# A change to a kernel

A Trainium2 kernel in raw Bass. Each change is traced through the code before it is run; then its result is given, and at the end why.

## The inputs

The reference program's inputs, by name, type and shape:

~~~text
x: float32 [16, 100, 256]
ctx_1024: float32 [16, 361, 256]
L0_xattn_Wq: float32 [256, 256]
L0_xattn_bq: float32 [256]
L0_xattn_Wk: float32 [256, 256]
L0_xattn_bk: float32 [256]
L0_xattn_Wv: float32 [256, 256]
L0_xattn_bv: float32 [256]
L0_xattn_Wo: float32 [256, 256]
L0_xattn_bo: float32 [256]
L0_ffn_gate_w: float32 [32, 256]
L0_ffn_gate_bias: float32 [32]
L0_ffn_w_gate: float32 [32, 128, 256]
L0_ffn_w_up: float32 [32, 128, 256]
L0_ffn_w_down: float32 [32, 256, 128]
L0_ffn_sh_gate: float32 [256, 256]
L0_ffn_sh_up: float32 [256, 256]
L0_ffn_sh_down: float32 [256, 256]
~~~

## The kernel

This version passes the check below. Parts that the changes do not touch are left out, as marked.

~~~python
from contextlib import ExitStack
import concourse.bass as bass
from concourse import mybir
ALU = mybir.AluOpType
ACT = mybir.ActivationFunctionType
AX = mybir.AxisListType
F32 = mybir.dt.float32
F32R = mybir.dt.float32r
BF16 = mybir.dt.bfloat16
P = 128
D = 256
KC = D // P
NB = 16
S = 100
NG = 4
BG = NB // NG
TG = BG * S
T = NB * S
NH = 16
DH = D // NH
HC = NH // KC
QUADS = NH // 4
VW = DH + 2
VX = VW + DH
KQ_DMAS = HC + 1
NE = 32
NX = NE + 2
FI = 128
NGRP = 8
EPG = NE // NGRP
TOPG = 4
EPS = 1e-5
ROUTE_SCALE = 2.5
HALVES = 2
CPH = 2
STEPS = NX * CPH
CST = P + TG + NGRP * NGRP + BG
MASKED = -1e30
TAKEN = -3e38
RING = (4, 5, 5, 4)
def block_kernel(nc, x, ctx_t, w_attn, w_gate_t, col_bias, row_bias, gate_bias, w_exp, consts, out_t):
    comb = nc.dram_tensor("combine_rows", (NX, T), F32).ap()
    with ExitStack() as top:
        sem = lambda name: top.enter_context(nc.semaphore(name))
        keep = lambda name, shape, dt=F32: top.enter_context(nc.sbuf_tensor(name, shape, dt))
        ps = top.enter_context(nc.psum_tensor("ps", [P, 8, 512], F32))
        proj_part = ExitStack()
        tmp = lambda name, shape, dt=F32: proj_part.enter_context(nc.sbuf_tensor(name, shape, dt))
# ... lines 49 to 65 left out
        tmp = lambda name, shape, dt=F32: part.enter_context(nc.sbuf_tensor(name, shape, dt))
        cst = tmp("cst", [P, CST])
        ident = cst[:, 0:128]
        mask_f = cst[:, 128:128 + TG]
        earlier = cst[0:S, 528:592]
        minus_half = cst[0:S, 592:596]
        ident_b = tmp("ident_b", [S, S], BF16)
        mask_b = tmp("mask_b", [S, TG], BF16)
        wa = tmp("wa", [P, 4, KC, D])
        wa_hi = tmp("wa_hi", [P, 4, KC, D], F32R)
        wa_lo = tmp("wa_lo", [P, 4, KC, D], F32R)
        wg = tmp("wg", [P, KC, NE])
        wg_hi = tmp("wg_hi", [P, KC, NE], F32R)
        wg_lo = tmp("wg_lo", [P, KC, NE], F32R)
        cb_qk = tmp("cb_qk", [P, 2, KC])
        rb_vo = tmp("rb_vo", [S, 2, D])
        gb = tmp("gb", [S, NE])
        half_rows = tmp("half_rows", [2, T])
        q_all = tmp("q_all", [P, 2, KC, T], F32R)
        k_all = tmp("k_all", [P, 2, KC, T], F32R)
        q_hi_all, q_lo_all = q_all[:, 0], q_all[:, 1]
        k_hi_all, k_lo_all = k_all[:, 0], k_all[:, 1]
        v_all = tmp("v_all", [S, NB, D])
        pass_part = ExitStack()
        loop = lambda name, shape, dt=F32: pass_part.enter_context(nc.sbuf_tensor(name, shape, dt))
        k_blocks = loop("k_blocks", [P, 2, 2, KC, HC, S], F32R)
        q_now = loop("q_now", [P, 2, 2, KC, S], F32R)
        v_s = loop("v_s", [S, 2, NH, VX], F32R)
        pad_f = loop("pad_f", [S, 2, NH, 2])
        nm = loop("nm", [S, NH])
        nm_scaled = loop("nm_scaled", [S, NH])
        prob = loop("prob", [S, NH * S])
        pt_hi = loop("pt_hi", [S, 2, 4 * S], F32R)
        pt_lo = loop("pt_lo", [S, 2, 4 * S], F32R)
        rden = loop("rden", [S, NH])
        o_sum = loop("o_sum", [S, NH, DH])
        on = loop("on", [S, D])
        ot_hi = loop("ot_hi", [P, KC, S], F32R)
        ot_lo = loop("ot_lo", [P, KC, S], F32R)
        x_r = loop("x_r", [S, 4, D])
        x1 = loop("x1", [S, 2, D])
        h1 = loop("h1", [S, 2, D])
        st2 = loop("st2", [S, 6])
        mv2 = loop("mv2", [S, 2])
        ve2 = loop("ve2", [S, 1])
        rstd2 = loop("rstd2", [S, 1])
        pass_part.close()
        logit_t = tmp("logit_t", [NE, T])
        rt = tmp("rt", [S, 8, NB * NE])
        pair_max = tmp("pair_max", [S, NB * NGRP, 2])
        pair_min = tmp("pair_min", [S, NB * NGRP, 2])
# ... lines 117 to 120 left out
        wsum = tmp("wsum", [S, 2, NB])
        comb_t = tmp("comb_t", [NE, T])
        part.close()
        w_hi = keep("w_hi", [P, 2, 3 * D], F32R)
# ... lines 125 to 132 left out
        const_cast = sem("const_cast"); w_hi_ready = sem("w_hi_ready"); w_lo_ready = sem("w_lo_ready")
        v_pad = sem("v_pad"); blocks_zeroed = sem("blocks_zeroed"); half_ready = sem("half_ready"); half_out = sem("half_out")
        x_in = sem("x_in"); ctx_in = sem("ctx_in")
        st_done = sem("st_done"); mv_done = sem("mv_done"); var_ready = sem("var_ready")
# ... lines 137 to 143 left out
        xr_ready = sem("xr_ready"); v_hi_ready = sem("v_hi_ready"); v_lo_ready = sem("v_lo_ready")
        score_psum = sem("score_psum"); max_ready = sem("max_ready"); nm_ready = sem("nm_ready")
        prob_ready = sem("prob_ready")
        pt_psum = sem("pt_psum"); pt_hi_ready = sem("pt_hi_ready"); pt_lo_ready = sem("pt_lo_ready")
        pv_psum = sem("pv_psum"); o_read = sem("o_read"); on_ready = sem("on_ready")
        ot_psum = sem("ot_psum"); ot_hi_ready = sem("ot_hi_ready"); ot_lo_ready = sem("ot_lo_ready")
# ... lines 150 to 163 left out
        def wait_alone(eng, semaphore, value, met, met_value):
            value = value if isinstance(value, int) else eng.snap(eng.to_reg(value))
            eng.wait_ge(met, met_value)
            eng.wait_ge(semaphore, value)
        def each_batch(eng, work):
            work(0, 0, 0)
            with eng.Fori(0, NG - 1) as g:
                for i in range(1, 5):
                    work(4 * g + i, i % 4, g + i // 4)
            for B in range(NB - 3, NB):
                work(B, B % 4, B // 4)
        last_batch = lambda B: isinstance(B, int) and B == NB - 1
        batch_cols = lambda B: bass.ds(B * S, S)
        def attention_over(eng):
            eng.wait_ge(cmbt_ready, 2)
            eng.wait_ge(cmb_out, 16)
        @block.sync
        def _(sp):
            sp.dma_start(cst[:], consts).then_inc(const_in, 16)
            def loads(g):
                sp.dma_start(x_g[:], x[:, bass.ds(g * BG, BG), :]).then_inc(x_in, 16)
                sp.dma_start(ctx_f[:], ctx_t[:, :, bass.ds(g * TG, TG)]).then_inc(ctx_in, 16)
            sp.dma_start(wa[:], w_attn).then_inc(weight_in, 16)
            loads(0)
            sp.dma_start(wg[:], w_gate_t).then_inc(weight_in, 16)
            sp.dma_start(cb_qk[:], col_bias).then_inc(bias_in, 16)
            sp.dma_start(rb_vo[:], row_bias.rearrange("(o a) d -> o a d", o=1).to_broadcast([S, 2, D])).then_inc(bias_in, 16)
            sp.dma_start(gb[:], gate_bias.rearrange("(o e) -> o e", o=1).to_broadcast([S, NE])).then_inc(bias_in, 16)
            sp.wait_ge(half_ready, 1)
            sp.dma_start(comb[NE:NX, :], half_rows[:]).then_inc(half_out, 16)
            with sp.Fori(0, NG - 1) as g:
                wait_alone(sp, xn_ready, BG * g + BG, half_ready, 1)
                wait_alone(sp, ctx_lo_ready, g + 1, half_ready, 1)
                sp.wait_ge(ctx_hi_ready, g + 1)
                loads(g + 1)
            def batch_loads(B, j):
                s = j % 2
                for n in range(HC):
                    rows = slice(n * DH, (n + 1) * DH)
                    sp.dma_start(f(k_blocks[rows, s, :, :, n, :]), f(k_all[rows, :, :, batch_cols(B)])).then_inc(kq_in[s], 16)
                sp.dma_start(f(q_now[:, s]), f(q_all[:, :, :, batch_cols(B)])).then_inc(kq_in[s], 16)
            def residual_load(B, j):
                sp.dma_start(x_r[:, j:j + 1, :], x[:, bass.ds(B, 1), :]).then_inc(xr_in[j], 16)
            sp.wait_ge(blocks_zeroed, 2)
            for groups, batches in ((1, (0, 1)), (NG, ())):
                for ready in (k_hi_ready, k_lo_ready, q_hi_ready, q_lo_ready):
                    sp.wait_ge(ready, KC * groups)
                for B in batches:
                    batch_loads(B, B)
            residual_load(0, 0)
            def later_loads(B, j):
                wait_alone(sp, nm_ready, B - 1, half_ready, 1)
                batch_loads(B, j)
                residual_load(B - 1, (j - 1) % 4)
            with sp.Fori(0, NG - 1) as g:
                for i in range(2, 6):
                    later_loads(4 * g + i, i % 4)
            for B in range(NB - 2, NB):
                later_loads(B, B % 4)
            sp.wait_ge(x1_ready, NB - 4)
            residual_load(NB - 1, (NB - 1) % 4)
            def gate_up_load(e, slot):
                sp.dma_start(w_raw[:, slot, 0:2 * D],
                             w_exp[bass.ds(e, 1), :, 0:2 * D].rearrange("o p n -> p (o n)")).then_inc(wr_in[slot], 16)
            def down_load(e, slot):
                sp.dma_start(w_raw[:, slot, 2 * D:],
                             w_exp[bass.ds(e, 1), :, 2 * D:].rearrange("o p n -> p (o n)")).then_inc(wd_in[slot], 16)
            def combine_loads(h, e, slot):
                row = comb[bass.ds(e, 1), h * CPH * TG:(h + 1) * CPH * TG]
                sp.dma_start(cw[:, slot, :], row.to_broadcast([P, CPH * TG])).then_inc(cw_in[slot], 16)
            for slot in range(2):
                gate_up_load(slot, slot)
                down_load(slot, slot)
            sp.wait_ge(cmbt_ready, 2)
            sp.dma_start(comb[0:NE, :], comb_t[:]).then_inc(cmb_out, 16)
            sp.wait_ge(half_out, 16)
            sp.wait_ge(cmb_out, 16)
            for slot in range(2):
                combine_loads(0, slot, slot)
            def pair_loads(h, e):
                for slot in range(2):
                    E = h * NX + e + slot
                    wait_alone(sp, gu_lo, E - 1, half_ready, 1)
                    gate_up_load(e + slot, slot)
                    wait_alone(sp, dn_lo, E - 1, half_ready, 1)
                    down_load(e + slot, slot)
                    wait_alone(sp, weighted, CPH * (E - 1), half_ready, 1)
                    combine_loads(h, e + slot, slot)
            def output_stores(h):
                for c in range(CPH):
                    for m in range(KC):
                        sp.wait_ge(y_ready, (h * CPH + c) * KC + m + 1)
                        sp.dma_start(out_t[m * P:(m + 1) * P, (h * CPH + c) * TG:(h * CPH + c + 1) * TG],
                                     y_out[:, c * KC + m, :]).then_inc(y_stored, 16)
            with sp.Fori(1, NX // 2) as q:
                pair_loads(0, 2 * q)
            pair_loads(1, 0)
            output_stores(0)
            with sp.Fori(1, NX // 2) as q:
                pair_loads(1, 2 * q)
            output_stores(1)
            sp.wait_ge(y_stored, 16 * HALVES * 4)
        @block.gpsimd
        def _(pool):
            pool.memset(half_rows[:], 0.5).then_inc(half_ready, 1)
            pool.memset(pad_f[:, :, :, 0:1], 1.0).then_inc(v_pad, 1)
            pool.memset(pad_f[:, :, :, 1:2], 0.0).then_inc(v_pad, 1)
            pool.wait_ge(v_pad, 2)
            pool.tensor_copy(v_s[:, :, :, DH:VW], pad_f[:]).then_inc(v_pad, 1)
            pool.wait_ge(const_in, 16)
            pool.wait_ge(bias_in, 48)
            with pool.Fori(0, NG) as g:
                pool.wait_ge(ctx_hi_ready, g + 1)
                pool.tensor_tensor(ctx_lo[:], ctx_f[:], f(ctx_hi[:]), ALU.subtract).then_inc(ctx_lo_ready, 1)
                pool.wait_ge(var_ready, g + 1)
                pool.tensor_tensor(rstd[:], ve[:], minus_half, ALU.pow).then_inc(rstd_ready, 1)
            def v_low(B, s):
                pool.wait_ge(v_hi_ready, B + 1)
                pool.tensor_tensor(v_s[:, s, :, VW:VX], v_all[:, bass.ds(B, 1), :].rearrange("p o (h d) -> p (o h) d", d=DH),
                                   f(v_s[:, s, :, 0:DH]), ALU.subtract).then_inc(v_lo_ready, 1)
            def second_rstd(B):
                pool.wait_ge(var2_ready, B + 1)
                pool.tensor_tensor(rstd2[:], ve2[:], minus_half[:, 0:1], ALU.pow).then_inc(rstd2_ready, 1)
            def batch(B, j, turns):
                pool.wait_ge(xr_in[j], 16 * (turns + 1))
                pool.tensor_tensor(x_r[:, j, :], x_r[:, j, :], rb_vo[:, 1, :], ALU.add).then_inc(xr_ready, 1)
                if not (isinstance(B, int) and B == 0):
                    second_rstd(B - 1)
                if not last_batch(B):
                    v_low(B + 1, (j + 1) % 2)
            v_low(0, 0)
# ... lines 295 to 298 left out
            def weigh(N, s, E, new_expert):
                if new_expert:
                    pool.wait_ge(cw_in[(s // 2) % 2], 16 * E)
                pool.wait_ge(gated, N + 1)
                pool.tensor_tensor(act[:, s, :], act[:, s, :], cw[:, (s // 2) % 2, (s % 2) * TG:(s % 2 + 1) * TG],
                                   ALU.mult).then_inc(weighted, 1)
            with pool.Fori(0, HALVES * STEPS // 4) as p:
                for s in range(4):
                    weigh(4 * p + s, s, p + 1, s % 2 == 0)
        @block.scalar
        def _(a):
            a.wait_ge(const_in, 16)
            a.activation(ident_b[:], cst[0:S, 0:S], ACT.Copy).then_inc(const_cast, 1)
            a.activation(mask_b[:], mask_f[0:S, :], ACT.Copy).then_inc(const_cast, 1)
            def context(g):
                a.wait_ge(ctx_in, 16 * (g + 1))
                a.activation(ctx_hi[:], ctx_f[:], ACT.Copy).then_inc(ctx_hi_ready, 1)
            def projections(g):
                cols = bass.ds(g * TG, TG)
# ... lines 318 to 321 left out
                a.wait_ge(xt_psum, g + 1)
                a.activation(xt_hi[:], ps[:, 2:2 + KC, 0:TG], ACT.Copy).then_inc(xt_hi_ready, 1)
                if not (isinstance(g, int) and g == NG - 1):
                    a.wait_ge(v_psum, 2 * g + 2)
                    context(g + 1)
                for m in range(KC):
                    a.wait_ge(q_psum, KC * g + m + 1)
                    a.activation(q_hi_all[:, m, cols], ps[:, 6 + m, 0:TG], ACT.Identity,
                                 bias=cb_qk[:, 0, m:m + 1]).then_inc(q_hi_ready, 1)
            context(0)
            a.wait_ge(weight_in, 32)
            a.activation(wa_hi[:], wa[:], ACT.Copy).then_inc(w_hi_ready, 1)
            a.activation(wg_hi[:], wg[:], ACT.Copy).then_inc(w_hi_ready, 1)
            a.wait_ge(bias_in, 48)
            with a.Fori(0, NG - 1) as g:
                projections(g)
            projections(NG - 1)
            def v_high(B, s):
                a.activation(v_s[:, s, :, 0:DH], v_all[:, bass.ds(B, 1), :].rearrange("p o (h d) -> p (o h) d", d=DH),
                             ACT.Copy).then_inc(v_hi_ready, 1)
            def exps(B):
                a.wait_ge(nm_ready, B + 1)
                for h in range(NH):
                    a.activation(prob[:, h * S:(h + 1) * S], ps[0:S, h // 4, (h % 4) * S:(h % 4 + 1) * S], ACT.Exp,
                                 bias=nm_scaled[:, h:h + 1], scale=DH ** -0.5).then_inc(prob_ready, 1)
            def o_high(B):
                a.wait_ge(ot_psum, B + 1)
                a.activation(ot_hi[:], ps[:, 7, 8 * VX:8 * VX + KC * S].rearrange("p (k q) -> p k q", k=KC),
                             ACT.Copy).then_inc(ot_hi_ready, 1)
            def norm_out(B):
                a.wait_ge(ht_psum, B + 1)
                a.activation(h_hi_all[:, :, batch_cols(B)], ps[:, 5, 0:KC * S].rearrange("p (k q) -> p k q", k=KC),
                             ACT.Copy).then_inc(h_hi_ready, 1)
                a.activation(x1t_all[:, :, batch_cols(B)], ps[:, 5, KC * S:2 * KC * S].rearrange("p (k q) -> p k q", k=KC),
                             ACT.Copy).then_inc(x1t_ready, 1)
            def batch(B, j, turns):
                for b in range(QUADS):
                    a.wait_ge(pt_psum, QUADS * B + b + 1)
                    a.activation(pt_hi[:, b % 2, :], ps[0:S, RING[b], 0:TG], ACT.Copy).then_inc(pt_hi_ready, 1)
                    if b == 0 and not (isinstance(B, int) and B == 0):
                        o_high(B - 1)
                if not last_batch(B):
                    v_high(B + 1, (j + 1) % 2)
                    exps(B + 1)
                if not (isinstance(B, int) and B == 0):
                    norm_out(B - 1)
            a.wait_ge(v_ready, 2 * NG)
            v_high(0, 0)
            exps(0)
            each_batch(a, batch)
            o_high(NB - 1)
            norm_out(NB - 1)
            for c in range(NG):
                a.wait_ge(lt_psum, c + 1)
                a.activation(logit_t[:, c * TG:(c + 1) * TG], ps[0:NE, c, 0:TG], ACT.Copy).then_inc(lt_ready, 1)
            a.wait_ge(logit_psum, 1)
            a.activation(rt[:, 0, :], ps[0:S, 4, :], ACT.Tanh, scale=0.5).then_inc(tanh_ready, 1)
            for i in range(2):
                a.wait_ge(cmbt_psum, i + 1)
                a.activation(comb_t[:, 2 * i * TG:2 * (i + 1) * TG].rearrange("p (c t) -> p c t", c=2),
                             ps[0:NE, 2 * i:2 * i + 2, 0:TG], ACT.Copy).then_inc(cmbt_ready, 1)
            def split_gu(loaded, slot):
                a.wait_ge(wr_in[slot], 16 * loaded)
                a.activation(w_hi[:, slot, 0:2 * D], w_raw[:, slot, 0:2 * D], ACT.Copy).then_inc(gu_hi, 1)
            def split_dn(loaded, slot):
                a.wait_ge(wd_in[slot], 16 * loaded)
                a.activation(w_hi[:, slot, 2 * D:], w_raw[:, slot, 2 * D:], ACT.Copy).then_inc(dn_hi, 1)
            def lead(N, s, pair):
                a.wait_ge(gu_psum, N + 1)
                a.activation(act[:, s, :], ps[:, 4 + 2 * (s % 2), 0:TG], ACT.Tanh, scale=0.5).then_inc(tanh_e, 1)
            def split(N, s, pair):
                if s % 2 == 1:
                    split_dn(pair + 1, s // 2)
                elif not (isinstance(N, int) and N // 2 + 1 >= HALVES * NX):
                    split_gu(pair + 1 + s // 2, (s // 2 + 1) % 2)
            def lag(N, s):
                a.wait_ge(weighted, N + 1)
                a.activation(a_hi[:, s, :], act[:, s, :], ACT.Copy).then_inc(a_hi_ready, 1)
            attention_over(a)
            split_gu(1, 0)
# ... lines 402 to 417 left out
        def _(v):
# ... lines 419 to 421 left out
            def norm(g):
# ... lines 423 to 428 left out
                v.wait_ge(mv_done, BG * (g + 1))
                v.tensor_scalar(ve[:], mv[:, :, 1], EPS, None, ALU.add).then_inc(var_ready, 1)
                v.wait_ge(rstd_ready, g + 1)
                for j in range(BG):
                    v.tensor_scalar(xn[:, j, :], x_g[:, j, :], mv[:, j, 0:1], rstd[:, j:j + 1],
                                    ALU.subtract, ALU.mult).then_inc(xn_ready, 1)
            def projections(g):
                cols = bass.ds(g * TG, TG)
# ... lines 437 to 442 left out
                for i in range(2):
                    v.wait_ge(v_psum, 2 * g + i + 1)
                    v.tensor_tensor(v_all[:, bass.ds(g * BG + 2 * i, 2), :],
                                    ps[0:S, 4 + i, :].rearrange("p (b d) -> p b d", b=2),
                                    rb_vo[:, 0, :].unsqueeze(1).to_broadcast([S, 2, D]), ALU.add).then_inc(v_ready, 1)
                if not (isinstance(g, int) and g == NG - 1):
                    norm(g + 1)
                for m in range(KC):
                    v.wait_ge(q_hi_ready, KC * g + m + 1)
                    v.scalar_tensor_tensor(q_lo_all[:, m, cols], ps[:, 6 + m, 0:TG], cb_qk[:, 0, m:m + 1],
                                           f(q_hi_all[:, m, cols]), ALU.add, ALU.subtract).then_inc(q_lo_ready, 1)
            norm(0)
            v.wait_ge(w_hi_ready, 2)
            v.tensor_tensor(wa_lo[:], wa[:], f(wa_hi[:]), ALU.subtract).then_inc(w_lo_ready, 1)
            v.tensor_tensor(wg_lo[:], wg[:], f(wg_hi[:]), ALU.subtract).then_inc(w_lo_ready, 1)
            v.wait_ge(bias_in, 48)
            with v.Fori(0, NG - 1) as g:
                projections(g)
            projections(NG - 1)
            def maximum(B, i):
                v.wait_ge(score_psum, 2 * B + i + 1)
                v.tensor_reduce(nm[:, 8 * i:8 * i + 8].rearrange("p (r n) -> p r n", r=2),
                                ps[0:S, 2 * i:2 * i + 2, 0:TG].rearrange("p r (n k) -> p r n k", k=S), AX.X, ALU.max,
                                negate=True).then_inc(max_ready, 1)
            def scale_maximum(B):
                v.wait_ge(max_ready, 2 * B + 2)
                v.tensor_scalar(nm_scaled[:], nm[:], DH ** -0.5, None, ALU.mult).then_inc(nm_ready, 1)
            def low_part(B, b):
                v.wait_ge(pt_hi_ready, QUADS * B + b + 1)
                v.tensor_tensor(pt_lo[:, b % 2, :], ps[0:S, RING[b], 0:TG], f(pt_hi[:, b % 2, :]),
                                ALU.subtract).then_inc(pt_lo_ready, 1)
            def residual(B, j):
                v.wait_ge(xr_ready, B + 1)
                v.wait_ge(proj_psum, B + 1)
                v.tensor_tensor(x1[:, j % 2, :], ps[0:S, 4, 0:D], x_r[:, j, :], ALU.add).then_inc(x1_ready, 1)
            def norm_stats(B, j):
                wait_alone(v, x1_ready, B + 1, const_in, 16)
                v.bn_stats(st2[:], x1[:, j % 2, :]).then_inc(st2_done, 1)
                wait_alone(v, st2_done, B + 1, const_in, 16)
                v.bn_aggr(mv2[:], st2[:]).then_inc(mv2_done, 1)
                v.wait_ge(mv2_done, B + 1)
                v.tensor_scalar(ve2[:], mv2[:, 1:2], EPS, None, ALU.add).then_inc(var2_ready, 1)
            def normalise(B, j):
                v.wait_ge(rstd2_ready, B + 1)
                v.tensor_scalar(h1[:, j % 2, :], x1[:, j % 2, :], mv2[:, 0:1], rstd2[:], ALU.subtract,
                                ALU.mult).then_inc(h1_ready, 1)
            def rows_out(B):
                v.wait_ge(pv_psum, B + 1)
                o = ps[0:S, 6:8, 0:8 * VX].rearrange("p b (h d) -> p b h d", d=VX)
                by_bank = lambda ap: ap.rearrange("p (b h) d -> p b h d", b=2)
                v.tensor_copy(by_bank(o_sum[:]), o[:, :, :, VW:VX]).then_inc(o_read, 1)
                v.reciprocal(rden[:].rearrange("p (b h) -> p b h", b=2), o[:, :, :, DH]).then_inc(o_read, 1)
                v.wait_ge(o_read, 4 * B + 2)
                v.tensor_tensor(by_bank(o_sum[:]), by_bank(o_sum[:]), o[:, :, :, 0:DH], ALU.add).then_inc(o_read, 2)
                v.wait_ge(o_read, 4 * B + 4)
                v.tensor_tensor(on[:].rearrange("p (h d) -> p h d", d=DH), o_sum[:],
                                rden[:].unsqueeze(2).to_broadcast([S, NH, DH]), ALU.mult).then_inc(on_ready, 1)
            def o_low(B):
                v.wait_ge(ot_hi_ready, B + 1)
                v.tensor_tensor(ot_lo[:], ps[:, 7, 8 * VX:8 * VX + KC * S].rearrange("p (k q) -> p k q", k=KC), f(ot_hi[:]),
                                ALU.subtract).then_inc(ot_lo_ready, 1)
            def norm_low(B):
                v.wait_ge(x1t_ready, B + 1)
                v.tensor_tensor(h_lo_all[:, :, batch_cols(B)], ps[:, 5, 0:KC * S].rearrange("p (k q) -> p k q", k=KC),
                                f(h_hi_all[:, :, batch_cols(B)]), ALU.subtract).then_inc(h_lo_ready, 1)
            def batch(B, j, turns):
                first = isinstance(B, int) and B == 0
                more = not last_batch(B)
                low_part(B, 0)
                if more:
                    maximum(B + 1, 0)
                if not first:
                    o_low(B - 1)
                low_part(B, 1)
                if more:
                    maximum(B + 1, 1)
                    scale_maximum(B + 1)
                if not first:
                    residual(B - 1, (j - 1) % 4)
                low_part(B, 2)
                if not first:
                    norm_stats(B - 1, (j - 1) % 4)
                low_part(B, 3)
                if not first:
                    normalise(B - 1, (j - 1) % 4)
                rows_out(B)
                if not first:
                    norm_low(B - 1)
            v.sem_inc(h_lo_ready, 1)
            maximum(0, 0)
            maximum(0, 1)
            scale_maximum(0)
            each_batch(v, batch)
            o_low(NB - 1)
            residual(NB - 1, (NB - 1) % 4)
            norm_stats(NB - 1, (NB - 1) % 4)
            normalise(NB - 1, (NB - 1) % 4)
            norm_low(NB - 1)
            done = [0]
            def then(*instructions):
                for i in instructions:
                    i.then_inc(step, 1)
                done[0] += len(instructions)
                v.wait_ge(step, done[0])
            def route():
                R = lambda i: rt[:, i, :]
                by_group = lambda ap: ap.rearrange("p (n e) -> p n e", e=EPG)
                v.wait_ge(tanh_ready, 1)
                then(v.tensor_scalar(R(1), R(0), 0.5, 0.5, ALU.mult, ALU.add))
                then(v.tensor_tensor(R(2).rearrange("p (b e) -> p b e", e=NE), R(1).rearrange("p (b e) -> p b e", e=NE),
                                        gb[:].unsqueeze(1).to_broadcast([S, NB, NE]), ALU.add))
                pairs = R(2).rearrange("p (n t) -> p n t", t=2)
                then(v.tensor_tensor(pair_max[:].rearrange("p n t -> p (n t)"), pairs[:, :, 0], pairs[:, :, 1], ALU.max),
# ... lines 556 to 565 left out
                then(v.tensor_tensor(cmpa[:], other, own, ALU.is_gt), v.tensor_tensor(cmpb[:], other, own, ALU.is_equal))
                then(v.tensor_tensor(flat(cmpb[:]), flat(cmpb[:]), earlier.unsqueeze(1).to_broadcast([S, NB, NGRP * NGRP]), ALU.mult))
                then(v.tensor_tensor(cmpa[:], cmpa[:], cmpb[:], ALU.add))
                then(v.tensor_reduce(gs[:, 2, :].rearrange("p (b n) -> p b n", n=NGRP), cmpa[:], AX.X, ALU.add))
                then(v.tensor_scalar(gs[:, 3, :], gs[:, 2, :], float(TOPG), None, ALU.is_lt))
                then(v.tensor_tensor(by_group(R(3)), by_group(R(2)),
                                        gs[:, 3, :].unsqueeze(2).to_broadcast([S, NB * NGRP, EPG]), ALU.mult))
                part_of = lambda i, b: rt[:, i, b * NE:(b + 1) * NE]
                then(*[v.max(best[:, b, :], part_of(3, b)) for b in range(NB)])
                then(*[v.match_replace(part_of(4, b), best[:, b, :], part_of(3, b), TAKEN) for b in range(NB)])
                then(v.tensor_tensor(R(5), R(4), R(3), ALU.not_equal))
                then(v.tensor_tensor(R(6), R(5), R(1), ALU.mult))
                then(v.tensor_reduce(wsum[:, 0, :], R(6).rearrange("p (b e) -> p b e", e=NE), AX.X, ALU.add))
                then(v.tensor_scalar(wsum[:, 1, :], wsum[:, 0, :], 1e-20, None, ALU.add))
                then(v.reciprocal(wsum[:, 0, :], wsum[:, 1, :]))
                v.scalar_tensor_tensor(R(7).rearrange("p (b e) -> p b e", e=NE), R(6).rearrange("p (b e) -> p b e", e=NE),
                                       ROUTE_SCALE / 2, wsum[:, 0, :].unsqueeze(2).to_broadcast([S, NB, NE]),
                                       ALU.mult, ALU.mult).then_inc(cmb_ready, 1)
            route()
            def split_gu(count, slot):
                v.wait_ge(gu_hi, count)
                v.tensor_tensor(w_lo[:, slot, 0:2 * D], w_raw[:, slot, 0:2 * D], f(w_hi[:, slot, 0:2 * D]),
                                ALU.subtract).then_inc(gu_lo, 1)
            def lead(N, s):
                v.wait_ge(tanh_e, N + 1)
                v.scalar_tensor_tensor(act[:, s, :], act[:, s, :], 1.0, ps[:, 4 + 2 * (s % 2), 0:TG], ALU.add,
                                       ALU.mult).then_inc(opened, 1)
                v.wait_ge(opened, N + 1)
                v.tensor_tensor(act[:, s, :], act[:, s, :], ps[:, 5 + 2 * (s % 2), 0:TG], ALU.mult).then_inc(gated, 1)
            def split_at(pair, s, last=False):
                if s % 2 == 1:
                    slot = s // 2
                    v.wait_ge(dn_hi, 2 * pair + slot + 1)
                    v.tensor_tensor(w_lo[:, slot, 2 * D:], w_raw[:, slot, 2 * D:], f(w_hi[:, slot, 2 * D:]),
                                    ALU.subtract).then_inc(dn_lo, 1)
                elif not last:
                    split_gu(2 * pair + s // 2 + 2, (s // 2 + 1) % 2)
            def lag(N, s):
                v.wait_ge(a_hi_ready, N + 1)
                v.tensor_tensor(a_lo[:, s, :], act[:, s, :], f(a_hi[:, s, :]), ALU.subtract).then_inc(a_lo_ready, 1)
            def outputs(h):
                v.wait_ge(down_done, STEPS * (h + 1))
                for c in range(CPH):
                    for m in range(KC):
                        if h:
                            v.wait_ge(y_stored, 16 * (c * KC + m + 1))
                        v.tensor_tensor(y_out[:, c * KC + m, :], ps[:, c * KC + m, 0:TG],
                                        x1t_all[:, m, (h * CPH + c) * TG:(h * CPH + c + 1) * TG],
                                        ALU.add).then_inc(y_ready, 1)
# ... lines 615 to 628 left out
            for k in range(total - 4, total):
# ... lines 630 to 632 left out
                if k + 1 < total:
                    split_at((k + 1) // 4, (k + 1) % 4, last=(k + 1) // 2 + 1 >= HALVES * NX)
            outputs(1)
        @block.tensor
        def _(t):
            def product(out, pairs):
                n = 3 * len(pairs)
                i = 0
                for w_h, w_l, m_h, m_l in pairs:
                    for w, m in ((w_h, m_h), (w_h, m_l), (w_l, m_h)):
                        last = t.matmul(out, w, m, start=(i == 0), stop=(i == n - 1))
                        i += 1
                return last
            t.wait_ge(const_in, 16)
            t.wait_ge(const_cast, 2)
            t.wait_ge(w_lo_ready, 2)
            with t.Fori(0, NG) as g:
                t.wait_ge(ctx_hi_ready, g + 1)
                t.wait_ge(ctx_lo_ready, g + 1)
# ... lines 652 to 656 left out
                for k in range(KC):
                    for j in range(BG):
                        last = t.transpose(ps[:, 2 + k, j * S:(j + 1) * S], xn[:, j, k * P:(k + 1) * P], ident[0:S, 0:S])
                last.then_inc(xt_psum, 1)
                for j in range(BG):
# ... lines 662 to 674 left out
            def scores(B, j, b):
                s = j % 2
                m, n = b // 2, slice(4 * (b % 2), 4 * (b % 2) + 4)
                out = ps[0:S, b, 0:TG]
                t.matmul(out, ident_b[:], mask_b[:], start=True, stop=False, skip_group_check=True)
                for q_part, k_part in ((0, 0), (0, 1), (1, 0)):
                    last = t.matmul(out, q_now[:, s, q_part, m, :], k_blocks[:, s, k_part, m, n, :], start=False,
                                    stop=q_part == 1, skip_group_check=True)
                return last
            def half_scores(B, j, turns, i):
                if i == 0:
                    t.wait_ge(kq_in[j % 2], KQ_DMAS * 16 * (2 * turns + j // 2 + 1))
                for b in (2 * i, 2 * i + 1):
                    last = scores(B, j, b)
                last.then_inc(score_psum, 1)
            def turn(B, b):
                for n in range(4):
                    last = t.transpose(ps[0:S, RING[b], n * S:(n + 1) * S],
                                       prob[:, (4 * b + n) * S:(4 * b + n + 1) * S], ident[0:S, 0:S])
                last.then_inc(pt_psum, 1)
            def values(B, j, b):
                if b == 0:
                    t.wait_ge(v_lo_ready, B + 1)
                t.wait_ge(pt_hi_ready, QUADS * B + b + 1)
                t.wait_ge(pt_lo_ready, QUADS * B + b + 1)
                for n in range(4):
                    h = 4 * b + n
                    c = slice(n * S, (n + 1) * S)
                    at = (h % 8) * VX
                    t.matmul(ps[0:S, 6 + h // 8, at:at + VX], pt_hi[:, b % 2, c], v_s[:, j % 2, h, :], start=True, stop=False,
                             skip_group_check=True)
                    last = t.matmul(ps[0:S, 6 + h // 8, at:at + VW], pt_lo[:, b % 2, c], v_s[:, j % 2, h, 0:VW], start=False,
                                    stop=True, skip_group_check=True)
                return last
            def turn_output(B):
                t.wait_ge(on_ready, B + 1)
                for k in range(KC):
                    last = t.transpose(ps[:, 7, 8 * VX + k * S:8 * VX + (k + 1) * S], on[:, k * P:(k + 1) * P], ident[0:S, 0:S])
                last.then_inc(ot_psum, 1)
            def project(B):
                t.wait_ge(ot_hi_ready, B + 1)
                t.wait_ge(ot_lo_ready, B + 1)
                product(ps[0:S, 4, 0:D], [(ot_hi[:, k, :], ot_lo[:, k, :], wa_hi[:, 3, k, :], wa_lo[:, 3, k, :])
                                          for k in range(KC)]).then_inc(proj_psum, 1)
            def turn_rows(B, j):
                t.wait_ge(h1_ready, B + 1)
                for i, rows in enumerate((h1, x1)):
                    for k in range(KC):
                        last = t.transpose(ps[:, 5, (KC * i + k) * S:(KC * i + k + 1) * S],
                                           rows[:, j % 2, k * P:(k + 1) * P], ident[0:S, 0:S])
                last.then_inc(ht_psum, 1)
            def batch(B, j, turns):
                first = isinstance(B, int) and B == 0
                more = not last_batch(B)
                ahead = (B + 1, (j + 1) % 4, turns + (j + 1) // 4)
                t.wait_ge(prob_ready, NH * B + 8)
                turn(B, 0)
                if more:
                    half_scores(*ahead, 0)
                if not first:
                    turn_output(B - 1)
                    t.wait_ge(h_lo_ready, B)
                turn(B, 1)
                t.wait_ge(prob_ready, NH * (B + 1))
                if more:
                    half_scores(*ahead, 1)
                values(B, j, 0)
                if not first:
                    project(B - 1)
                values(B, j, 1)
                turn(B, 2)
                if not first:
                    t.wait_ge(x1_ready, B)
                turn(B, 3)
                values(B, j, 2)
                values(B, j, 3).then_inc(pv_psum, 1)
                if not first:
                    turn_rows(B - 1, (j - 1) % 4)
            t.wait_ge(v_pad, 3)
            half_scores(0, 0, 0, 0)
            half_scores(0, 0, 0, 1)
            each_batch(t, batch)
            def logits(c):
                t.wait_ge(h_lo_ready, BG * (c + 1) + 1)
                cols = slice(c * TG, (c + 1) * TG)
                product(ps[0:NE, c, 0:TG], [(wg_hi[:, k, :], wg_lo[:, k, :], h_hi_all[:, k, cols], h_lo_all[:, k, cols])
                                            for k in range(KC)]).then_inc(lt_psum, 1)
            logits(0)
            turn_output(NB - 1)
# ... lines 764 to 768 left out
            for b in range(NB):
                if b == NB - BG:
                    logits(NG - 1)
                t.wait_ge(lt_ready, b // BG + 1)
                last = t.transpose(ps[0:S, 4, b * NE:(b + 1) * NE], logit_t[:, b * S:(b + 1) * S], ident[0:NE, 0:NE])
            last.then_inc(logit_psum, 1)
            t.wait_ge(cmb_ready, 1)
            for b in range(NB):
                last = t.transpose(ps[0:NE, b // BG, (b % BG) * S:(b % BG + 1) * S], rt[:, 7, b * NE:(b + 1) * NE],
                                   ident[0:S, 0:S])
                if b % 8 == 7:
                    last.then_inc(cmbt_psum, 1)
            def gate_up(N, s, col, experts):
                slot = s // 2
                if s % 2 == 0:
                    t.wait_ge(gu_hi, experts)
                    t.wait_ge(gu_lo, experts)
                if not (isinstance(N, int) and N < 2):
                    t.wait_ge(gated, N - 1)
                for part_of in range(2):
# ... lines 789 to 809 left out
            for h in range(HALVES):
# ... lines 811 to 820 left out
                for s in range(4):
                    N = (h + 1) * STEPS - 4 + s
# ... lines 823 to 825 left out
def constants():
    import numpy as np
    cst = np.zeros((P, CST), np.float32)
    cst[:, 0:P] = np.eye(P)
    causal = np.where(np.arange(S)[None, :] <= np.arange(S)[:, None], 0.0, MASKED)
    cst[0:S, P:P + TG] = np.tile(causal, (1, 4))
    g = np.arange(NGRP)
    cst[:, P + TG:P + TG + NGRP * NGRP] = (g[None, :] < g[:, None]).reshape(1, -1)
    cst[:, -BG:] = -0.5
    return cst
def kernel(x, ctx_1024, L0_xattn_Wq, L0_xattn_bq, L0_xattn_Wk, L0_xattn_bk, L0_xattn_Wv, L0_xattn_bv, L0_xattn_Wo,
# ... lines 837 to 841 left out
    A = np.asarray
# ... lines 843 to 861 left out
    args = [nc.dram_tensor(k, a.shape, mybir.dt.from_np(a.dtype), kind="ExternalInput").ap() for k, a in arrays.items()]
    out_t = nc.dram_tensor("out_t", (D, T), F32, kind="ExternalOutput").ap()
# ... lines 864 to 867 left out
~~~

## The check

Each version is built for the chip and then run in the instruction-level simulator with its race detector on. The run must end, and the outputs must be finite and agree with the reference within bounds. A version can fail by a data race, a semaphore race, a deadlock, NaN or inf, wrong values, a read of memory that it has not written, or a refusal by the build. The simulator fills memory that was never written with NaN and refuses most reads of bytes that still belong to an earlier tile. The race detector takes semaphore waits and drains, with what follows from them, as order. Queue order serves between TensorE's matmuls and transposes, except in the row-tile case below; on another engine it does not order a compute instruction's write after an earlier compute instruction's read, whatever the distance. It also counts as data races, when nothing orders them, two engines on one PSUM bank and 32-partition quadrant, reads included; two matmuls from different row tiles of one tiling mode into one bank and quadrant; and two Pool instructions in which different Q7 cores both read or both write the same 16 partitions, the cores being counted from each operand's start partition. A wait on an engine's compute instruction covers its earlier compute instructions. Most reads of SBUF or PSUM bytes last written under another tensor's name are refused, padding included.

## Change 1, to the kernel above

~~~diff
--- before.py
+++ after.py
@@ -94,7 +94,7 @@
         pad_f = loop("pad_f", [S, 2, NH, 2])
         nm = loop("nm", [S, NH])
         nm_scaled = loop("nm_scaled", [S, NH])
-        prob = loop("prob", [S, NH * S])
+        prob = loop("prob", [S, 2, NH * S])
         pt_hi = loop("pt_hi", [S, 2, 4 * S], F32R)
         pt_lo = loop("pt_lo", [S, 2, 4 * S], F32R)
         rden = loop("rden", [S, NH])
@@ -212,7 +212,7 @@
                     batch_loads(B, B)
             residual_load(0, 0)
             def later_loads(B, j):
-                wait_alone(sp, nm_ready, B - 1, half_ready, 1)
+                wait_alone(sp, nm_ready, 2 * (B - 1), half_ready, 1)
                 batch_loads(B, j)
                 residual_load(B - 1, (j - 1) % 4)
             with sp.Fori(0, NG - 1) as g:
@@ -339,11 +339,14 @@
             def v_high(B, s):
                 a.activation(v_s[:, s, :, 0:DH], v_all[:, bass.ds(B, 1), :].rearrange("p o (h d) -> p (o h) d", d=DH),
                              ACT.Copy).then_inc(v_hi_ready, 1)
-            def exps(B):
-                a.wait_ge(nm_ready, B + 1)
-                for h in range(NH):
-                    a.activation(prob[:, h * S:(h + 1) * S], ps[0:S, h // 4, (h % 4) * S:(h % 4 + 1) * S], ACT.Exp,
+            def exps(B, j, quad):
+                a.wait_ge(nm_ready, 2 * B + quad // 2 + 1)
+                for h in range(4 * quad, 4 * quad + 4):
+                    a.activation(prob[:, j % 2, h * S:(h + 1) * S], ps[0:S, h // 4, (h % 4) * S:(h % 4 + 1) * S], ACT.Exp,
                                  bias=nm_scaled[:, h:h + 1], scale=DH ** -0.5).then_inc(prob_ready, 1)
+            def high_part(B, b):
+                a.wait_ge(pt_psum, QUADS * B + b + 1)
+                a.activation(pt_hi[:, b % 2, :], ps[0:S, RING[b], 0:TG], ACT.Copy).then_inc(pt_hi_ready, 1)
             def o_high(B):
                 a.wait_ge(ot_psum, B + 1)
                 a.activation(ot_hi[:], ps[:, 7, 8 * VX:8 * VX + KC * S].rearrange("p (k q) -> p k q", k=KC),
@@ -355,19 +358,26 @@
                 a.activation(x1t_all[:, :, batch_cols(B)], ps[:, 5, KC * S:2 * KC * S].rearrange("p (k q) -> p k q", k=KC),
                              ACT.Copy).then_inc(x1t_ready, 1)
             def batch(B, j, turns):
-                for b in range(QUADS):
-                    a.wait_ge(pt_psum, QUADS * B + b + 1)
-                    a.activation(pt_hi[:, b % 2, :], ps[0:S, RING[b], 0:TG], ACT.Copy).then_inc(pt_hi_ready, 1)
-                    if b == 0 and not (isinstance(B, int) and B == 0):
-                        o_high(B - 1)
-                if not last_batch(B):
+                first = isinstance(B, int) and B == 0
+                more = not last_batch(B)
+                high_part(B, 0)
+                if not first:
+                    o_high(B - 1)
+                high_part(B, 1)
+                if more:
+                    for quad in range(3):
+                        exps(B + 1, j + 1, quad)
+                high_part(B, 2)
+                high_part(B, 3)
+                if more:
+                    exps(B + 1, j + 1, 3)
                     v_high(B + 1, (j + 1) % 2)
-                    exps(B + 1)
-                if not (isinstance(B, int) and B == 0):
+                if not first:
                     norm_out(B - 1)
             a.wait_ge(v_ready, 2 * NG)
             v_high(0, 0)
-            exps(0)
+            for quad in range(QUADS):
+                exps(0, 0, quad)
             each_batch(a, batch)
             o_high(NB - 1)
             norm_out(NB - 1)
@@ -464,9 +474,9 @@
                 v.tensor_reduce(nm[:, 8 * i:8 * i + 8].rearrange("p (r n) -> p r n", r=2),
                                 ps[0:S, 2 * i:2 * i + 2, 0:TG].rearrange("p r (n k) -> p r n k", k=S), AX.X, ALU.max,
                                 negate=True).then_inc(max_ready, 1)
-            def scale_maximum(B):
-                v.wait_ge(max_ready, 2 * B + 2)
-                v.tensor_scalar(nm_scaled[:], nm[:], DH ** -0.5, None, ALU.mult).then_inc(nm_ready, 1)
+                v.wait_ge(max_ready, 2 * B + i + 1)
+                v.tensor_scalar(nm_scaled[:, 8 * i:8 * i + 8], nm[:, 8 * i:8 * i + 8], DH ** -0.5, None,
+                                ALU.mult).then_inc(nm_ready, 1)
             def low_part(B, b):
                 v.wait_ge(pt_hi_ready, QUADS * B + b + 1)
                 v.tensor_tensor(pt_lo[:, b % 2, :], ps[0:S, RING[b], 0:TG], f(pt_hi[:, b % 2, :]),
@@ -509,14 +519,13 @@
                 first = isinstance(B, int) and B == 0
                 more = not last_batch(B)
                 low_part(B, 0)
+                if not first:
+                    o_low(B - 1)
                 if more:
                     maximum(B + 1, 0)
-                if not first:
-                    o_low(B - 1)
                 low_part(B, 1)
                 if more:
                     maximum(B + 1, 1)
-                    scale_maximum(B + 1)
                 if not first:
                     residual(B - 1, (j - 1) % 4)
                 low_part(B, 2)
@@ -531,7 +540,6 @@
             v.sem_inc(h_lo_ready, 1)
             maximum(0, 0)
             maximum(0, 1)
-            scale_maximum(0)
             each_batch(v, batch)
             o_low(NB - 1)
             residual(NB - 1, (NB - 1) % 4)
@@ -687,10 +695,10 @@
                 for b in (2 * i, 2 * i + 1):
                     last = scores(B, j, b)
                 last.then_inc(score_psum, 1)
-            def turn(B, b):
+            def turn(B, j, b):
                 for n in range(4):
                     last = t.transpose(ps[0:S, RING[b], n * S:(n + 1) * S],
-                                       prob[:, (4 * b + n) * S:(4 * b + n + 1) * S], ident[0:S, 0:S])
+                                       prob[:, j % 2, (4 * b + n) * S:(4 * b + n + 1) * S], ident[0:S, 0:S])
                 last.then_inc(pt_psum, 1)
             def values(B, j, b):
                 if b == 0:
@@ -727,14 +735,15 @@
                 first = isinstance(B, int) and B == 0
                 more = not last_batch(B)
                 ahead = (B + 1, (j + 1) % 4, turns + (j + 1) // 4)
+                t.wait_ge(prob_ready, NH * B + 4)
+                turn(B, j, 0)
                 t.wait_ge(prob_ready, NH * B + 8)
-                turn(B, 0)
                 if more:
                     half_scores(*ahead, 0)
                 if not first:
                     turn_output(B - 1)
                     t.wait_ge(h_lo_ready, B)
-                turn(B, 1)
+                turn(B, j, 1)
                 t.wait_ge(prob_ready, NH * (B + 1))
                 if more:
                     half_scores(*ahead, 1)
@@ -742,10 +751,10 @@
                 if not first:
                     project(B - 1)
                 values(B, j, 1)
-                turn(B, 2)
+                turn(B, j, 2)
                 if not first:
                     t.wait_ge(x1_ready, B)
-                turn(B, 3)
+                turn(B, j, 3)
                 values(B, j, 2)
                 values(B, j, 3).then_inc(pv_psum, 1)
                 if not first:
~~~

### Trace

1. The hunks, in order:
- `prob` grows from `[S, NH * S]` to `[S, 2, NH * S]`, 6400 bytes more per partition.
- `later_loads` waits for `nm_ready` at `2 * (B - 1)` instead of `B - 1`.
- The scalar engine's `exps` takes a slot and a quad, and waits for `nm_ready` at `2 * B + quad // 2 + 1`. `high_part` is split out.
- The scalar `batch` runs quads 0 to 2 of B+1 before `high_part(B, 2)`, and quad 3 and `v_high` after `high_part(B, 3)`. The prologue runs four quads.
- `maximum` scales its own half of `nm` and increments `nm_ready`; `scale_maximum` and its wait are gone.
- The vector `batch` puts `o_low(B - 1)` ahead of `maximum(B + 1, 0)`.
- `turn` takes j and reads `prob[:, j % 2]`. `turn(B, j, 0)` starts at `prob_ready` 16B+4; the wait for 16B+8 comes after it.

2. Space. From `cst` to `v_all` the bytes are 2384+200+800+24576+768+16+2048+128+6400+25600+25600+16384 = 104904. The loop tensors now sum to 64680 with `prob` at 12800, giving 169584. The three arrays `h_hi_all`, `h_lo_all`, `x1t_all`, indexed as [P, KC, T], would add 38400 if they lie below, making 207984. The Trainium skill's SBUF page gives about 208 KiB usable, 212992 bytes. Lines 49 to 65 and 125 to 132 are left out, so the place of `w_raw` (6144 bytes, loaded while attention still runs) is not visible. With it below as well, the sum is 214128, which would pass that figure. The total cannot be formed from the printed lines; this stays an open risk.

3. Slots of `prob`. Writer slot is `(j + 1) % 2` for B+1, reader slot is `j % 2` for B. At B=0 the scalar engine writes B=1 into slot 1 while slot 0 is read. At B=4g+3, j=3, so j+1=4 gives slot 0, and batch 4g+4 is read with j=0, slot 0. At B=13, 14, 15 j is 1, 2, 3 and parities agree.
Can `exps(B + 1)` overwrite data still read by `turn(B - 1, ...)`? The scalar engine first passes `pt_psum` at 4B+2 in `high_part(B, 1)`, an increment on tensor work later than every turn of B-1. Closed.

4. Reads of `prob`. `turn(B, j, 0)` reads quad 0, ready at 16B+4. `turn(B, j, 1)` comes after the wait for 16B+8. Quads 2 and 3 come after `t.wait_ge(prob_ready, NH * (B + 1))`. The quads are emitted in order 0, 1, 2, 3, so the counts name the right heads. For B=0 the values are 4, 8, 16; for B=15 they are 244, 248, 256.

5. PSUM banks 0 to 3. Quads 0 and 1 read banks 0 and 1 after `nm_ready` 2B+1. That follows the reduction over `ps[0:S, 0:2]`, which itself follows `score_psum` 2B+1. Could tensor or vector work on banks 2 and 3 at that moment collide? The banks differ, and the PSUM page makes the hazard one of bank and quadrant. Quads 2 and 3 wait for 2B+2, after the second reduction.
Rewriting: `half_scores(B+1, 0)` writes banks 0 and 1 after 16B+8, when quads 0 and 1 of B are done; `half_scores(B+1, 1)` writes banks 2 and 3 after 16B+16.

6. `nm` and `nm_scaled`. Vector queue order does not order a write after an earlier read. The reduction for B+1, i=0 writes `nm[:, 0:8]`, read earlier by the scaling of B. Its wait, `score_psum` 2B+3, follows `prob_ready` 16B+8, which follows `nm_ready` 2B+1, the increment on that scaling. For i=1 the chain is `score_psum` 2B+4, `prob_ready` 16B+16, `nm_ready` 2B+2. The same chains cover the activations that read `nm_scaled` as bias. The read of `nm` after the reduction is held by `v.wait_ge(max_ready, 2 * B + i + 1)`.
`max_ready` and `nm_ready` are each raised by one engine in order, so no wait can be met by a different increment.

7. Loads. `nm_ready` at 2(B-1) means both halves of batches 0 to B-2. For B=2 it is 2; for B=15 it is 28, batch 13. `batch_loads(B)` overwrites the slot of B-2, whose scores precede its maxima. `residual_load(B - 1)` reuses the `x_r` slot of B-5; `residual(B - 5)` stands in vector batch B-4, ahead of `maximum(B - 2, 1)` in batch B-3. The meaning is that of the old wait.

8. Banks 4 and 5. `RING` is 4, 5, 5, 4. The earlier `turn(B, j, 0)` writes bank 4 after `values(B - 1, ..., 3)` waited for `pt_lo_ready` 4B, so both readers are done. `project(B - 1)` writes bank 4 after `values(B, j, 0)` waited for the readers of quad 0. `turn(B, j, 3)` waits for `x1_ready` B. Bank 5 is guarded by `h_lo_ready` B before `turn(B, j, 1)`, whose last reader is `norm_low` after `norm_out`.
`pt_hi` slot 0 is rewritten after `pt_psum` 4B+3, issued after `values(B, j, 1)`.

9. `v_high(B + 1)` now follows quad 3 of the exponentials. It rewrites the `v_s` slot of B-1; `high_part(B, 3)` passed 4B+4, later than `values(B - 1, ...)`, which had waited for `v_lo_ready`. Its reader `values(B + 1, ..., 0)` waits through `v_lo_ready` B+2.

10. Is there a cycle? Scalar quad 2 of B+1 needs `nm_ready` 2B+4, thus `half_scores(B+1, 1)`, thus `prob_ready` 16B+16, raised in scalar batch B-1. It also needs the vector engine past `low_part(B, 1)`, which needs only `high_part(B, 1)`, already issued. `o_low(B - 1)` needs `o_high(B - 1)`, ahead of `high_part(B, 1)`, and `turn_output(B - 1)`, which needs `on_ready` B from the finished vector batch. `high_part(B, 2)` needs `turn(B, j, 2)`, hence `values(B, j, 1)` and `project(B - 1)`, which need only earlier work. In batch 0 the `first` branches drop out; in batch 15 `more` is false and nothing of batch 16 is awaited. No cycle appears.

11. Bank 7. `o_high` and `o_low` are ordered by `ot_hi_ready`; `values(B, j, 2)` writes bank 7 after `project(B - 1)` waited for both. Moving `o_low` earlier changes no wait.

12. Weighing. Every traced hazard closes. The riskiest new access is the early rewrite of `prob` by quads 0 to 2, closed by the second slot and `high_part(B, 1)`'s wait on `pt_psum`. The remaining doubt is space, resting on unseen allocations. A pass is the likelier outcome; a refusal by the build for space is the main alternative.

Verdict before the run: it passes the check (chance of passing: 75 in 100).

### Result

The version was refused by the build.

~~~text
AssertionError: ran out of SBUF while allocating tensor h1 (dt.float32[100, 2, 256]); need 2048B, have 736B (base=228608, top=229344)
  line 873, in kernel: block_kernel(nc, *args, out_t)
  line 107, in block_kernel: h1 = loop("h1", [S, 2, D])
  line 90, in <lambda>: loop = lambda name, shape, dt=F32: pass_part.enter_context(nc.sbuf_tensor(name, shape, dt))
~~~

## Why change 1 failed

Another version passed the same check. Against the failing version:

~~~diff
--- before.py
+++ after.py
@@ -80,7 +80,7 @@
         cb_qk = tmp("cb_qk", [P, 2, KC])
         rb_vo = tmp("rb_vo", [S, 2, D])
         gb = tmp("gb", [S, NE])
-        half_rows = tmp("half_rows", [2, T])
+        half_rows = tmp("half_rows", [2 * NG, TG])
         q_all = tmp("q_all", [P, 2, KC, T], F32R)
         k_all = tmp("k_all", [P, 2, KC, T], F32R)
         q_hi_all, q_lo_all = q_all[:, 0], q_all[:, 1]
@@ -190,7 +190,7 @@
             sp.dma_start(rb_vo[:], row_bias.rearrange("(o a) d -> o a d", o=1).to_broadcast([S, 2, D])).then_inc(bias_in, 16)
             sp.dma_start(gb[:], gate_bias.rearrange("(o e) -> o e", o=1).to_broadcast([S, NE])).then_inc(bias_in, 16)
             sp.wait_ge(half_ready, 1)
-            sp.dma_start(comb[NE:NX, :], half_rows[:]).then_inc(half_out, 16)
+            sp.dma_start(comb[NE:NX, :].rearrange("e (c t) -> (e c) t", t=TG), half_rows[:]).then_inc(half_out, 16)
             with sp.Fori(0, NG - 1) as g:
                 wait_alone(sp, xn_ready, BG * g + BG, half_ready, 1)
                 wait_alone(sp, ctx_lo_ready, g + 1, half_ready, 1)
~~~

The deciding rule comes from the message: an SBUF tensor must end at or below `top=229344`.

The change makes `prob` `[S, 2, NH * S]`. A partition then holds 2 x 1600 x 4 = 12800 bytes of it instead of 6400. At `h1` the base is 228608, so 736 bytes remain, while `[S, 2, D]` needs 2 x 256 x 4 = 2048.

With `h1` and the four small tensors after it (24 + 8 + 4 + 4 = 40 bytes), the stack would end at 230696 before any padding, 1352 too far. Without the added 6400 bytes the same sum ends at 224296, about 5048 under the top. That slack is what protected the passing kernel.

The repair does not touch `prob`. `half_rows` changes from `[2, T]`, 6400 bytes on each partition, to `[2 * NG, TG]`, 8 rows of 1600 bytes. SBUF is charged per partition, however few partitions a tensor uses, so 4800 bytes come back and the sum ends at 225896, 3448 under the top.

The DMA views `comb[NE:NX, :]` as `"(e c) t"`, 8 rows of 400, so the same 3200 values of 0.5 reach DRAM. This is a cure: the tensors now fit, and the second `prob` slot stays.

On a chip. The build refuses this version, so no program exists and nothing reaches a chip.

The trace in hindsight. Step 2 went wrong. It formed 214128 bytes, above its own figure of 212992, then set that aside because "the place of `w_raw` (6144 bytes, loaded while attention still runs) is not visible". It assumed that an unprinted allocation line leaves the place open.

The printed uses settle it. `gate_up_load(slot, slot)` and `down_load(slot, slot)` fill `w_raw` before `sp.wait_ge(cmbt_ready, 2)`, while tensors of `part` are in use. `h_hi_all`, `h_lo_all` and `x1t_all` are written inside the attention batches and read after them. All four therefore need bytes of their own.

The message agrees. Its base, less the 104904 bytes from `cst` to `v_all` and the 62592 from `k_blocks` to `x1`, leaves 61112. That is 16384 + 38400 + 6144 + 184; reading 16384 as the Trainium skill's SBUF reserve is likely, not shown.

Step 12 then called a pass "the likelier outcome" against that sum. The ordering steps 3 to 11 recount correctly, and no second fault was named.

To carry over. When a change doubles an SBUF buffer in a nearly full kernel, add the bytes per partition of everything that must be live together, taking liveness from the printed reads and writes where an allocation is not shown. Count a tensor of two partitions at its full row length.
